# A change to a kernel

A Trainium2 kernel in raw Bass. Each change is traced through the code before it is run; then its result is given, and at the end why.

## The inputs

From the reference program:

~~~python
kernel_name = 'mk_recurrent_d1_jaxref_r8_2b962f'
~~~

The reference program's inputs, by name, type and shape:

~~~text
L0_attn_x: float32 [16, 256, 128]
L0_attn_wq: float32 [32, 4, 4]
L0_attn_wk: float32 [32, 4, 4]
L0_attn_wv: float32 [32, 4, 4]
L0_attn_wi: float32 [4, 384]
L0_attn_bi: float32 [4]
L0_attn_wf: float32 [4, 384]
L0_attn_bf: float32 [4]
L0_attn_ln_w: float32 [128]
L0_ffn_router_w: float32 [128, 8]
L0_ffn_router_b: float32 [8]
L0_ffn_w1: float32 [8, 128, 1024]
L0_ffn_b1: float32 [8, 1024]
L0_ffn_w2: float32 [8, 512, 128]
L0_ffn_b2: float32 [8, 128]
~~~

## The kernel

This version passes the check below. Parts that the changes do not touch are left out, as marked.

~~~python
import itertools
from contextlib import ExitStack
import concourse.bass as bass
from concourse import mybir
F32 = mybir.dt.float32
F32R = mybir.dt.float32r
BF16 = mybir.dt.bfloat16
I32 = mybir.dt.int32
ALU = mybir.AluOpType
ACT = mybir.ActivationFunctionType
AX = mybir.AxisListType
P = 128
def mlstm_moe_block(nc, x, wq, wk, wv, wi, bi, wf, bf, ln_w, router_w, router_b, w1, b1, w2, b2, out):
    B, S, D = x.shape
    NTOK = B * S
    T = NTOK // P
    NH = bi.shape[0]
    DH = D // NH
    DA = DH + 1
    E = w1.shape[0]
    H2 = w1.shape[2]
    HID = H2 // 2
    HC = HID // P
    R = B * NH
    NBLK = T + E - 1
    NX = 4
    CH = 3
    assert NBLK % CH == 0 and S == 2 * P and D == P and R == 64
    NCH = NBLK // CH
    XG = 8
    TG = T // XG
    NV = (T + 2) // 3
    DVE_VL = (3, 5, 7, 8, 10)
    GS = 8
    FORGET = 3
    PICK_BANK = (2, 3, 3, 4)
    PICK_COL = (0, 0, S, 0)
    NBS = B // 4
    RIGHTS = {0: ((1, 2), (1, 3))}
    RIGHTS.update({b: ((2 + (b - 1) // 4, (b - 1) % 4),) for b in range(1, 4 * (NBS - 2) + 1)})
    NEG = -1.0e30
    GROUPS = [(0, 4), (4, 4), (8, 4), (12, 4)]
    NPC = 8
    TP = T // NPC
    NSTEPS = 25
    SQUARES_AT = {1: (0, 1), 8: (2,), 9: (3,), 16: (4,), 17: (5,), 24: (6,), 25: (7,)}
    SCAT_AT = [0, 0] + [b for b in range(2, 14) for _ in range(2 if b in (2, 3, 4, 5, 7, 9) else 3)]
    assert len(SCAT_AT) == T
    GT = 8
    EPS_LN = 1e-5
    EPS_N = 1e-8
    NL = E + 2 * NH
    VL = D + NL
    BIG = 3.0e38
    xs_dram = nc.dram_tensor("xs_sorted", (NBLK * P, D), F32).ap()
    y_dram = nc.dram_tensor("y_tokens", (NTOK, D), F32).ap()
    nrow_dram = nc.dram_tensor("negated_rows", (E, H2), F32).ap()
    x_t = x.rearrange("b (k p) d -> p (b k) d", p=P)
    y_t = y_dram.rearrange("(b p k) d -> p b (k d)", p=P, k=2)
    x_pairs = x.rearrange("b (p k) d -> p b (k d)", k=2)
    out_t = out.rearrange("b (p k) d -> p b (k d)", k=2)
    ctx = ExitStack()
    with ctx:
        def sb(name, shape, dt=F32):
            return ctx.enter_context(nc.sbuf_tensor(name, shape, dt))
        def sem(name):
            return ctx.enter_context(nc.semaphore(name))
        x_sb = sb("x_sb", [P, T, D])
        xn = sb("xn", [P, T, D])
        xnT = sb("xnT", [P, NTOK])
        u_all = sb("u_all", [P, T, NH, DA])
        w1_sb = sb("w1_sb", [P, E, H2])
        yg = w1_sb[:, :, :].rearrange("p e h -> p (e h)")[:, 0:T * D].rearrange("p (t d) -> p t d", d=D)
        wc = sb("wc", [P, 3, H2])
        xsT = sb("xsT", [P, 2, D])
        w2_sb = sb("w2_sb", [P, E * HC * D])
        xs_sb = sb("xs_sb", [P, NX, CH, D])
        ident = sb("ident", [P, P])
        ident_bf = sb("ident_bf", [P, P], BF16)
        tril = sb("tril", [P, P], BF16)
        ones_bf = sb("ones_bf", [P, P], BF16)
        zeros = sb("zeros", [P, S])
# ... lines 83 to 96 left out
        NR = 64
# ... lines 98 to 125 left out
        idx = sb("idx", [P, NBLK], I32)
# ... lines 127 to 154 left out
        ys_sb = ffn[:, 0:2 * CH * D].rearrange("p (i n d) -> p i n d", i=2, n=CH)
        yb = ffn[:, 6 * D:8 * D].rearrange("p (i d) -> p i d", i=2)
        sy = ffn[:, 8 * D:10 * D].rearrange("p (i d) -> p i d", i=2)
# ... lines 158 to 162 left out
        head_bank = ctx.enter_context(nc.psum_tensor("head_bank", [P, NH, 512], F32))
        bank = [ctx.enter_context(nc.psum_tensor(f"bank{i}", [P, 512], F32)) for i in (0, 1, 6, 7)]
        bank[2:2] = [head_bank[:, h, :] for h in range(NH)]
        xT_bank = [bank[i] for i in (0, 1, 6, 7)]
        def rows_bank(j):
            return bank[4][:, 0:P] if j >= 2 else bank[7][:, (2 + j) * P:(3 + j) * P]
# ... lines 169 to 171 left out
        s_yb = sem("s_yb")
        s_xna = sem("s_xna")
        s_xnp = sem("s_xnp")
        s_zero = sem("s_zero")
# ... lines 176 to 194 left out
        s_scat = sem("s_scat")
        s_bexp = sem("s_bexp")
        s_wc = sem("s_wc")
# ... lines 198 to 200 left out
        s_sc = sem("s_sc")
# ... lines 202 to 209 left out
        s_uu = sem("s_uu")
        s_yp = sem("s_yp")
        s_ye = sem("s_ye")
        s_yst = [sem(f"s_yst{i}") for i in range(NX)]
        s_yg = [sem(f"s_yg{i}") for i in range(NPC)]
        s_norm = sem("s_norm")
        s_sy = sem("s_sy")
        s_id = sem("s_id")
        s_fina = sem("s_fina")
        s_sum = sem("s_sum")
        s_sq = sem("s_sq")
        s_prod = sem("s_prod")
        s_out = sem("s_out")
# ... lines 223 to 258 left out
        s_idx = sem("s_idx")
# ... lines 260 to 265 left out
        s_ind = sem("s_ind")
        s_tri = sem("s_tri")
        s_cnt0 = sem("s_cnt0")
        s_maskc = sem("s_maskc")
        s_lc = sem("s_lc")
        s_uones = sem("s_uones")
        s_xone = sem("s_xone")
        s_xr = sem("s_xr")
        s_gamma = sem("s_gamma")
        NSMALL = 7
        block = ctx.enter_context(nc.Block())
        @block.sync
        def _(sp):
            def pairs_of(rows, g):
                return rows[:, g * TP:(g + 1) * TP, :].rearrange("p (b k) d -> p b (k d)", k=2)
            for i in range(XG):
                sp.dma_start(x_sb[:, i * TG:(i + 1) * TG, :], x_t[:, i * TG:(i + 1) * TG, :]).then_inc(s_x[i], 16)
            sp.dma_start(last_rows, w1[:, D - 1, :]).then_inc(s_lr, 16)
            for e in range(E):
                sp.dma_start(w1_sb[:, e, :], w1[e]).then_inc(s_w1, 16)
            sp.wait_ge(s_neg, 1)
            sp.dma_start(nrow_dram, last_rows).then_inc(s_nr, 16)
            blank = b2_sb[:, :, :].rearrange("p e d -> p (e d)")
            rows_of_p = xs_dram.rearrange("(p n) d -> p (n d)", p=P)
            whole = NBLK * D // (E * D)
            sp.wait_ge(s_pz, 1)
            sp.dma_start(rows_of_p[:, 0:whole * E * D].rearrange("p (n c) -> p n c", n=whole),
                         blank.unsqueeze(1).to_broadcast([P, whole, E * D])).then_inc(s_fill, 16)
            sp.dma_start(rows_of_p[:, whole * E * D:NBLK * D], blank[:, 0:NBLK * D - whole * E * D]).then_inc(s_fill, 16)
            sp.wait_ge(s_w1, 16 * E)
            sp.dma_start(w1_sb[P - 1:P, :, :], b1.unsqueeze(0)).then_inc(s_b1, 16)
            sp.wait_ge(s_sc, 6)
            sp.dma_start(w2_sb[:, :].rearrange("p (e c d) -> p e c d", e=E, c=HC),
                         w2.rearrange("e (c p) d -> p e c d", p=P)).then_inc(s_w2, 16)
            sp.wait_ge(s_fill, 32)
            sp.dma_start(b2_sb[:, :, :], b2.partition_broadcast(P)).then_inc(s_w2, 16)
            sp.wait_ge(s_scat, 16 * T)
            for c in range(NCH):
                if c >= NX:
                    sp.wait_ge(s_xsp, (c - NX + 1) * CH)
                    sp.wait_ge(s_idx, c - NX + 1)
                sp.dma_start(xs_sb[:, c % NX, :, :],
                             xs_dram[c * CH * P:(c + 1) * CH * P, :].rearrange("(n p) d -> p n d", p=P)).then_inc(s_xs[c % NX], 16)
                if c == NX + 1:
                    sp.wait_ge(s_sc, B)
                    for g in range(NPC):
                        sp.dma_start(pairs_of(x_sb, g), x_pairs[:, g * TP // 2:(g + 1) * TP // 2, :]).then_inc(s_xr, 16)
            for i in range(NX):
                sp.wait_ge(s_yst[i], 16 * CH * len(range(i, NCH, NX)))
            for g in range(NPC):
                sp.dma_start(pairs_of(yg, g), y_t[:, g * TP // 2:(g + 1) * TP // 2, :]).then_inc(s_yg[g], 16)
            for g in range(NPC):
                sp.wait_ge(s_fina, g + 1)
                sp.dma_start(out_t[:, g * TP // 2:(g + 1) * TP // 2, :], pairs_of(yg, g)).then_inc(s_out, 16)
            sp.wait_ge(s_out, 16 * NPC)
        @block.gpsimd
        def _(pool):
            pool.memset(zeros[:, :], 0.0).then_inc(s_zero, 1)
            pool.memset(ident[:, :], 0.0).then_inc(s_const, 1)
            pool.memset(block4[:, :], 1.0).then_inc(s_const, 1)
            pool.memset(center[:, :, :], -1.0 / DH).then_inc(s_const, 1)
            pool.wait_ge(s_const, 3)
            pool.affine_select(out=ident[:, :], in_=ident[:, :], compare_op=ALU.not_equal, fill=1.0,
                               base=0, pattern=[[-1, P]], channel_multiplier=1).then_inc(s_const, 1)
            b4 = block4[:, :].rearrange("p (g o) -> p g o", o=4)
# ... lines 331 to 343 left out
            for n in (2, 0, 1):
                pool.tensor_tensor(natbd[:, n, :].rearrange("p (g i) -> p g i", i=4),
                                   block4[:, :].rearrange("p (g i) -> p g i", i=4),
                                   nat[:, n, :].unsqueeze(1).to_broadcast([P, P // 4, 4]), ALU.mult).then_inc(s_nat, 1)
            def normalised(g):
                pool.wait_ge(s_rsq, g + 1)
                for t in (GS * g + 3, GS * g + 6, GS * g + 7):
                    pool.tensor_scalar(xn[:, t, :], x_sb[:, t, :], rstd[:, t:t + 1], nmr[:, t:t + 1],
                                       ALU.mult, ALU.add).then_inc(s_xnp, 1)
            normalised(0)
            pool.wait_ge(s_pz, 2)
            for x in range(2):
                for n in range(3):
                    q0 = 12 * x + 4 * n
                    cells = pick[:, :, n, :].rearrange("p j (i q) -> p j i q", q=32)[:, :, :, q0:q0 + NH]
                    pool.tensor_copy(cells, ident[:, R * x:R * (x + 1)].rearrange("p (h j i) -> p j i h", h=NH, i=4)).then_inc(s_pick, 1)
            pool.memset(u_all[:, :, :, 0:1], 1.0).then_inc(s_uones, 1)
            pool.memset(triones[:, :], 1.0).then_inc(s_tri, 1)
            pool.memset(maskn[:, :, :], 0.0).then_inc(s_maskc, 1)
# ... lines 363 to 371 left out
            pool.iota(desc8[:, :], [[-1, E]], base=E, channel_multiplier=0,
                      allow_small_or_imprecise_dtypes=True).then_inc(s_cnt0, 1)
            pool.iota(blk_start[:, :], [[P, NBLK]], base=0, channel_multiplier=0,
                      allow_small_or_imprecise_dtypes=True).then_inc(s_cnt0, 1)
            pool.iota(blk_pos[:, :], [[P, NBLK]], base=0, channel_multiplier=1,
                      allow_small_or_imprecise_dtypes=True).then_inc(s_cnt0, 1)
            normalised(2)
            pool.wait_ge(s_maskc, 1)
            pool.affine_select(out=maskn[:, :, :], in_=maskn[:, :, :], compare_op=ALU.is_ge, fill=NEG,
                               base=0, pattern=[[0, NH], [1, P]], channel_multiplier=-1).then_inc(s_maskc, 1)
            pool.tensor_copy(ident_bf[:, :], ident[:, :]).then_inc(s_maskc, 1)
            normalised(3)
            pool.memset(xsT[:, :, :], 1.0).then_inc(s_xone, 1)
            pool.wait_ge(s_small, 16 * 4)
            pool.tensor_scalar(gamma[:, :], gamma[:, :], 1.0, None, ALU.add).then_inc(s_gamma, 1)
            last_of_head = gamma[:, :].rearrange("p (h d) -> p h d", h=NH)[:, :, DH - 1:DH]
            pool.wait_ge(s_gamma, 1)
            pool.tensor_scalar(last_of_head, last_of_head, -1.0, None, ALU.mult).then_inc(s_gamma, 1)
            pool.wait_ge(s_nr, 16)
            pool.wait_ge(s_w1, 16 * E)
# ... lines 392 to 394 left out
            pool.wait_ge(s_xT, T // 4)
            pool.iota(xn[:, :, D - 1:D].bitcast(I32), [[P, T], [0, 1]], base=0, channel_multiplier=1).then_inc(s_id, 1)
            pool.wait_ge(s_id, 1)
            pool.wait_ge(s_fill, 32)
            pool.wait_ge(s_pos, 1)
            for t in range(T):
                if SCAT_AT[t] != (SCAT_AT[t - 1] if t else 0):
                    pool.wait_ge(s_sc, SCAT_AT[t])
                pool.indirect_dma_start(xs_dram, bass.IndirectOffsetOnAxis(ap=pos[:, t:t + 1], axis=0),
                                        xn[:, t, :], None).then_inc(s_scat, 16)
            for j in range(NBLK):
                pool.wait_ge(s_ye, j + 1)
                pool.wait_ge(s_idx, j // CH + 1)
                pool.indirect_dma_start(y_dram, bass.IndirectOffsetOnAxis(ap=idx[:, j:j + 1], axis=0),
                    ys_sb[:, j // CH % 2, j % CH, :], None, bounds_check=NTOK - 1, oob_is_err=False).then_inc(s_yst[j // CH % NX], 16)
        @block.scalar
        def _(act):
            act.dma_start(nat[:, 2, :], wv.rearrange("h o i -> (h o) i")).then_inc(s_wsmall, 16)
            act.dma_start(gates_raw[0:NH, :], wf).then_inc(s_wsmall, 16)
            act.dma_start(gates_raw[NH:2 * NH, :], wi).then_inc(s_wsmall, 16)
            act.dma_start(wvl[:, D:D + E], router_w).then_inc(s_wsmall, 16)
            act.dma_start(nat[:, 0, :], wq.rearrange("h o i -> (h o) i")).then_inc(s_wsmall, 16)
            act.dma_start(nat[:, 1, :], wk.rearrange("h o i -> (h o) i")).then_inc(s_wsmall, 16)
            def rsqrt_start(g):
                gt = slice(GS * g, GS * (g + 1))
                act.wait_ge(s_var, g + 1)
                act.activation(ra[:, gt], veps[:, gt], ACT.Sqrt).then_inc(s_y0, 1)
            def normalised(g):
                act.wait_ge(s_rsq, g + 1)
                for t in (GS * g + 1, GS * g + 2, GS * g + 5):
                    act.activation(xn[:, t, :], x_sb[:, t, :], ACT.Identity, scale=rstd[:, t:t + 1],
                                   bias=nmr[:, t:t + 1]).then_inc(s_xna, 1)
            def xT_copy(q):
                act.wait_ge(s_xT, q + 1)
                act.activation(xnT[:, q * 512:(q + 1) * 512], xT_bank[q % 4][:, :], ACT.Copy).then_inc(s_xTe, 1)
            def evac_vl(c):
                n = min(3, T - 3 * c)
                act.wait_ge(s_vl, c + 1)
                src = bank[2 + c % 4][:, 0:n * VL].rearrange("p (t c) -> p t c", c=VL)
                act.activation(lgt[:, 3 * c:3 * c + n, :], src[:, :, D:VL], ACT.Copy)
                act.activation(u_all[:, 3 * c:3 * c + n, :, 1:DH],
                               src[:, :, 0:D].rearrange("p t (h d) -> p t h d", h=NH)[:, :, :, 0:DH - 1], ACT.Copy).then_inc(s_vla, 1)
            act.preload_act_table_set("sqrt_and_others")
            rsqrt_start(0)
# ... lines 439 to 442 left out
            act.wait_ge(s_wT, 1)
            act.activation(wvl[:, 0:D], bank[4][:, P:2 * P], ACT.Copy).then_inc(s_wts, 1)
            act.activation(wvl[:, D + E:VL], bank[4][:, 2 * P:2 * P + 2 * NH], ACT.Copy).then_inc(s_wts, 1)
            act.activation(wqk[:, :], bank[4][:, 0:P], ACT.Copy, scale=float(DH) ** -0.5).then_inc(s_wts, 1)
            rsqrt_start(1)
            xT_copy(0)
# ... lines 449 to 451 left out
            act.wait_ge(s_lr, 16)
            act.activation(last_rows, last_rows, ACT.Copy, scale=-1.0).then_inc(s_neg, 1)
            rsqrt_start(2)
            xT_copy(2)
# ... lines 456 to 469 left out
            def evac_q(c):
                act.wait_ge(s_q, c + 1)
                act.activation(q_all[:, c * 512:(c + 1) * 512], xT_bank[c % 4][:, :], ACT.Copy).then_inc(s_qe, 1)
            act.wait_ge(s_f, 1)
            act.activation(f_abs, f_tok, ACT.Abs).then_inc(s_e, 1)
# ... lines 475 to 480 left out
            act.wait_ge(s_gg2, 1)
            act.activation(gs[:, 0, :], bank[5][0:R, 0:S], ACT.Copy).then_inc(s_gs, 1)
            act.wait_ge(s_grest, 1)
            act.activation(gs[:, 1, :], grest, ACT.Copy).then_inc(s_gs, 1)
            evac_q(4)
            evac_q(5)
            def pick_copy(j, n):
                act.wait_ge(s_picked, j + 1)
                act.activation(sel[:, j:j + n, :].rearrange("p j s -> p (j s)"), bank[2 + j][:, 0:n * S], ACT.Copy).then_inc(s_sel, 1)
            def right_rows(j, h):
                act.activation(right[:, h, j, :], sel[:, j, :], ACT.Identity, scale=rmask[:, 0, h:h + 1],
                               bias=rmask[:, 1, h:h + 1]).then_inc(s_rt, 1)
# ... lines 493 to 498 left out
            act.wait_ge(s_picked, 3)
            act.activation(sel[:, 3, :], bank[4][:, 0:S], ACT.Copy).then_inc(s_seld, 1)
            act.wait_ge(s_sel, 2)
            def forget_row():
                act.wait_ge(s_fd, 1)
                act.activation(fdiff, fdiff, ACT.Exp).then_inc(s_flr, 1)
            def decay(b, m):
                act.wait_ge(s_ld, 3 * b + m + 1)
                if b >= 2:
                    act.wait_ge(s_cm, 2 * (b - 1))
                act.activation(dm[:, b % 2, :, m, :], bank[(3 * b + m) % 2][:, :].rearrange("p (h t) -> p h t", h=NH),
                               ACT.Exp).then_inc(s_dm, 1)
            def evac_u(b):
                act.wait_ge(s_ut, b + 1)
                if b >= 1:
                    act.wait_ge(s_o, b)
                act.activation(uTs[:, :], bank[6][:, 0:S], ACT.Copy).then_inc(s_ute, 1)
            def outputs(b):
                act.wait_ge(s_o, b + 1)
                if b == FORGET:
                    act.activation(tm[:, :, :], bank[7][:, 3 * P:3 * P + 2 * R].rearrange("p (k r) -> p k r", k=2), ACT.Copy).then_inc(s_tm, 1)
                act.activation(u_all[:, 2 * b:2 * b + 2, :, 0:DH],
                               bank[7][:, 0:2 * D].rearrange("p (k h d) -> p k h d", k=2, h=NH), ACT.Copy).then_inc(s_oe, 1)
            def copy_w(j):
                e = act.value_load(bexp_i[0:1, j:j + 1], min_val=0, max_val=E - 1)
                if j >= 3:
                    act.wait_ge(s_h, j - 2)
                act.activation(wc[:, j % 3, HID:H2], w1_sb[:, bass.ds(e, 1), HID:H2], ACT.Copy).then_inc(s_wc, 1)
            def evac_xs(j):
                act.wait_ge(s_xsp, j + 1)
                if j >= 2:
                    act.wait_ge(s_h, j - 1)
                act.activation(xsT[0:P - 1, j % 2, :], bank[4][0:P - 1, 0:P], ACT.Copy).then_inc(s_xse, 1)
            def first_xs():
                act.wait_ge(s_xone, 1)
                act.wait_ge(s_xsp, 2)
                act.activation(xsT[0:P - 1, :, :].rearrange("p j t -> p (j t)"), bank[7][0:P - 1, 2 * P:4 * P], ACT.Copy).then_inc(s_xse, 2)
            def squares(i):
                g, half = i // 2, i % 2
                b0, nb = GROUPS[g]
                t0 = half * GT // 2
                act.wait_ge(s_ut, B)
                act.wait_ge(s_lc, (b0 + nb) // 2)
                if g >= 2:
                    act.wait_ge(s_norm, NSTEPS * (g - 1))
                act.activation(sqs[g % 2][:, t0:t0 + GT // 2, :, :],
                               u_all[:, 2 * b0 + t0:2 * b0 + t0 + GT // 2, :, 1:DA], ACT.Square).then_inc(s_sq, 1)
            def gate(j):
                act.wait_ge(s_hg, j + 1)
                if j >= 2:
                    act.wait_ge(s_uu, j - 1)
                act.activation(sg[:, j % 2, :, :].rearrange("p c t -> p (c t)"), bank[2 * (j % 2) + 1][:, :],
                               ACT.Sigmoid).then_inc(s_th, 1)
            def sigmoid(j):
                act.wait_ge(s_yb, j + 1)
                if j >= 2:
                    act.wait_ge(s_ye, j - 1)
                act.activation(sy[:, j % 2, :], yb[:, j % 2, :], ACT.Sigmoid).then_inc(s_sy, 1)
            decay(0, 0)
            decay(0, 1)
# ... lines 559 to 602 left out
                    sigmoid(j - 2)
                if 1 <= j < NBLK:
                    gate(j)
                if j == 1:
                    outputs(B - 1)
                if j >= 2 and j != NBLK - 1:
                    sigmoid(j - 2)
                for i in SQUARES_AT.get(j, ()):
                    squares(i)
            for g in range(NPC):
                act.wait_ge(s_sum, g + 1)
                act.activation(yg[:, g * TP:(g + 1) * TP, :], bank[g][:, :].rearrange("p (t d) -> p t d", d=D), ACT.Copy).then_inc(s_fina, 1)
        @block.vector
        def _(dve):
            chain = [0]
            def link(ins, fill=None):
                chain[0] += 1
                ins.then_inc(s_chain, 1)
                if fill:
                    nxt = next(fill, None)
                    if nxt is not None:
                        chain[0] += 1
                        nxt.then_inc(s_chain, 1)
                dve.wait_ge(s_chain, chain[0])
            def rsqrt_steps(v, n):
                a, b, y, y2 = ra[:, 0:n], rb_[:, 0:n], ry[:, 0:n], ry2[:, 0:n]
                yield dve.tensor_scalar(a.bitcast(I32), v.bitcast(I32), 1, None, ALU.logical_shift_right)
                yield dve.tensor_scalar(y.bitcast(I32), a.bitcast(I32), -1.0, float(0x5F3759DF), ALU.mult, ALU.add)
                for _ in range(3):
                    yield dve.tensor_tensor(a, y, y, ALU.mult)
                    yield dve.scalar_tensor_tensor(b, a, -0.5, v, ALU.mult, ALU.mult)
                    yield dve.scalar_tensor_tensor(y2, b, 1.5, y, ALU.add, ALU.mult)
                    y, y2 = y2, y
                return y
            def stats_of(g, t0, t1):
                for t in range(GS * g + t0, GS * g + t1):
                    if t % TG == 0:
                        dve.wait_ge(s_x[t // TG], 16)
                    last = dve.bn_stats(stats[:, t, :], x_sb[:, t, :])
                return last
            def variance(g):
                gt = slice(GS * g, GS * (g + 1))
                for t in range(GS * g, GS * (g + 1)):
                    last = dve.bn_aggr(mv[:, t, :], stats[:, t, :])
                link(last)
                dve.tensor_scalar(veps[:, gt], mv[:, gt, 1], EPS_LN, None, ALU.add).then_inc(s_var, 1)
            def newton(g):
                gt = slice(GS * g, GS * (g + 1))
                dve.wait_ge(s_var, g + 1)
                dve.wait_ge(s_y0, g + 1)
                link(dve.reciprocal(ry[:, gt], ra[:, gt]))
                link(dve.tensor_tensor(rb_[:, gt], ry[:, gt], ry[:, gt], ALU.mult))
                link(dve.scalar_tensor_tensor(ry2[:, gt], rb_[:, gt], -0.5, veps[:, gt], ALU.mult, ALU.mult))
                link(dve.scalar_tensor_tensor(rstd[:, gt], ry2[:, gt], 1.5, ry[:, gt], ALU.add, ALU.mult))
                dve.scalar_tensor_tensor(nmr[:, gt], mv[:, gt, 0], -1.0, rstd[:, gt], ALU.mult, ALU.mult).then_inc(s_rsq, 1)
                dve.wait_ge(s_rsq, g + 1)
            def normalised(g):
                for t in (GS * g, GS * g + 4):
                    dve.tensor_scalar(xn[:, t, :], x_sb[:, t, :], rstd[:, t:t + 1], nmr[:, t:t + 1],
                                      ALU.mult, ALU.add).then_inc(s_xn, 1)
            def evac_vl(c):
                n = min(3, T - 3 * c)
                dve.wait_ge(s_vl, c + 1)
                src = bank[2 + c % 4][:, 0:n * VL].rearrange("p (t c) -> p t c", c=VL)
                dve.tensor_copy(lgt[:, 3 * c:3 * c + n, :], src[:, :, D:VL])
                dve.tensor_copy(u_all[:, 3 * c:3 * c + n, :, 1:DH],
                                src[:, :, 0:D].rearrange("p t (h d) -> p t h d", h=NH)[:, :, :, 0:DH - 1]).then_inc(s_vld, 1)
# ... lines 670 to 704 left out
            def route():
                yield dve.tensor_tensor(lg[:, :, :], lgt[:, :, 0:E], rb_sb[:, 0:E].unsqueeze(1).to_broadcast([P, T, E]), ALU.add)
                yield dve.tensor_reduce(rmax[:, :], lg[:, :, :], AX.X, ALU.max)
                yield dve.tensor_tensor(r1[:, :, :], lg[:, :, :], rmax[:, :].unsqueeze(2).to_broadcast([P, T, E]), ALU.is_equal)
                yield dve.tensor_tensor(lg[:, :, :], r1[:, :, :], desc8[:, :].unsqueeze(1).to_broadcast([P, T, E]), ALU.mult)
                yield dve.tensor_reduce(rmax[:, :], lg[:, :, :], AX.X, ALU.max)
# ... lines 711 to 763 left out
            def positions():
                dve.tensor_tensor(pos3[:, :, :], rank.rearrange("p (e t) -> p e t", e=E),
                                  edelta[:, :].unsqueeze(2).to_broadcast([P, E, T]), ALU.add).then_inc(s_rank, 1)
                dve.wait_ge(s_rank, 1)
                yield dve.tensor_tensor(pos3[:, :, :], pos3[:, :, :], oh[:, :, :], ALU.mult)
                yield dve.tensor_reduce(posf[:, :], pos3[:, :, :].rearrange("p e t -> p t e"), AX.X, ALU.add)
                dve.tensor_copy(pos[:, :], posf[:, :]).then_inc(s_pos, 1)
# ... lines 771 to 782 left out
            def copy_w(j):
                e = dve.value_load(bexp_i[0:1, j:j + 1], min_val=0, max_val=E - 1)
                if j >= 3:
                    dve.wait_ge(s_h, j - 2)
                dve.tensor_copy(wc[:, j % 3, 0:HID], w1_sb[:, bass.ds(e, 1), 0:HID]).then_inc(s_wv, 1)
            def weigh(b):
                dve.wait_ge(s_sc, b + 1)
                if b >= 2:
                    dve.wait_ge(s_ut, b - 1)
                for m0, m1 in ((0, 2), (2, 3)):
                    dve.wait_ge(s_dm, 3 * b + m1)
                    dve.tensor_tensor(cm[:, b % 2, :, m0:m1, :], dm[:, b % 2, :, m0:m1, :],
                                      head_bank[:, :, m0 * P:m1 * P].rearrange("p h (m t) -> p h m t", t=P), ALU.mult).then_inc(s_cm, 1)
            def left_rows(b):
                if b >= 4:
                    dve.wait_ge(s_ld, 3 * (b - 3))
                dve.tensor_scalar(left[:, b % 4, :], sel[:, b // 4, :], lmask[:, 0, b % 4:b % 4 + 1],
                                  lmask[:, 1, b % 4:b % 4 + 1], ALU.mult, ALU.add).then_inc(s_lf, 1)
            def last_columns(b):
                dve.wait_ge(s_oe, b + 2)
                rows = u_all[:, 2 * b:2 * b + 4, :, :]
                dve.tensor_reduce(rows[:, :, :, DH], rows[:, :, :, 1:DH], AX.X, ALU.add).then_inc(s_lc, 1)
# ... lines 805 to 830 left out
            def normalise(g):
# ... lines 832 to 848 left out
                yield dve.tensor_tensor(ssum[:, 0:n], ssum[:, 0:n], rden[:, 0:n], ALU.mult)
                yield dve.tensor_scalar(veps[:, 0:n], ssum[:, 0:n], EPS_LN, None, ALU.add)
                y = yield from rsqrt_steps(veps[:, 0:n], n)
                yield dve.tensor_tensor(coef[:, 0:n], y, rden[:, 0:n], ALU.mult)
                for a, b in halves:
                    yield dve.tensor_tensor(sq[:, a:b, :, :], uv[:, a:b, :, :],
                                            coef[:, a * NH:b * NH].rearrange("p (t h) -> p t h", h=NH).unsqueeze(3).to_broadcast([P, b - a, NH, DH]),
                                            ALU.mult)
                dve.wait_ge(s_gamma, 2)
                for a, b in halves:
                    last = dve.tensor_tensor(uv[:, a:b, :, :], sq[:, a:b, :, :],
                                             gamma[:, :].rearrange("p (h d) -> p h d", h=NH).unsqueeze(1).to_broadcast([P, b - a, NH, DH]),
                                             ALU.mult)
                    yield last
            def normalise_all(groups):
                for g in groups:
                    yield from normalise(g)
            def step(steps, count=1):
                for _ in range(count):
                    dve.wait_ge(s_norm, norms[0])
                    ins = next(steps, None)
                    if ins is None:
                        return False
                    norms[0] += 1
                    ins.then_inc(s_norm, 1)
                return True
            norms = [0]
            def finish():
                for g in range(NPC):
                    ts = slice(g * TP, (g + 1) * TP)
                    y = yg[:, ts, :]
                    hd = "p t (h d) -> p t h d"
                    dve.wait_ge(s_yg[g], 16)
                    dve.wait_ge(s_norm, NSTEPS * len(GROUPS))
                    dve.tensor_tensor(y.rearrange(hd, h=NH), y.rearrange(hd, h=NH), u_all[:, ts, :, 1:DA],
                                      ALU.mult).then_inc(s_prod, 1)
            def product(j):
                dve.wait_ge(s_th, j + 1)
                dve.wait_ge(s_h, j + 1)
                if j >= 2:
                    dve.wait_ge(s_yp, j - 1)
                flat = "p c t -> p (c t)"
                dve.tensor_tensor(uT[:, j % 2, :, :].rearrange(flat), bank[2 * (j % 2)][:, :], sg[:, j % 2, :, :].rearrange(flat),
                                  ALU.mult).then_inc(s_uu, 1)
            def add_bias(j):
                e = dve.value_load(bexp_i[0:1, j:j + 1], min_val=0, max_val=E - 1)
                dve.wait_ge(s_yp, j + 1)
                if j >= 2:
                    dve.wait_ge(s_ye, j - 1)
                dve.tensor_tensor(yb[:, j % 2, :].unsqueeze(1), bank[6 + j % 2][:, 0:D].unsqueeze(1), b2_sb[:, bass.ds(e, 1), :], ALU.add).then_inc(s_yb, 1)
            def silu(j):
                dve.wait_ge(s_yb, j + 1)
                dve.wait_ge(s_sy, j + 1)
                c = j // CH - 2
                if c >= 0 and j % CH == 0:
                    dve.wait_ge(s_yst[c % NX], 16 * CH * (c // NX + 1))
                dve.tensor_tensor(ys_sb[:, (j // CH) % 2, j % CH, :], sy[:, j % 2, :], yb[:, j % 2, :], ALU.mult).then_inc(s_ye, 1)
            def token_index(c):
                dve.wait_ge(s_xs[c % NX], 16 * (c // NX + 1))
                dve.tensor_tensor(idx[:, CH * c:CH * (c + 1)], xs_sb[:, c % NX, :, D - 1].bitcast(I32), past_i[:, CH * c:CH * (c + 1)],
                                  ALU.bitwise_or).then_inc(s_idx, 1)
            attention()
            dve.wait_ge(s_w2, 32)
            normals = normalise_all(range(len(GROUPS)))
            for j in range(NBLK + 2):
                if 1 <= j < NBLK - 1:
                    if j >= 2:
                        copy_w(j + 1)
                        step(normals)
                if j >= NBLK - 1:
                    silu(j - 2)
                if 1 <= j < NBLK:
                    product(j)
                    if j == 1:
                        last_columns(B - 2)
                    else:
                        step(normals)
                if j % CH == 1 and j < NBLK:
                    token_index(j // CH)
                if 1 <= j <= NBLK:
                    add_bias(j - 1)
                if 2 <= j < NBLK - 1:
                    silu(j - 2)
                    step(normals)
            while step(normals):
                pass
            finish()
        @block.tensor
        def _(pe):
            def keep_warm(n, b):
                for _ in range(n):
                    pe.matmul(bank[b][:, 0:S], zeros[:, 0:P], zeros[:, :], start=True, stop=True)
            def transposes(q):
                if q >= 4:
                    pe.wait_ge(s_xTe, q - 3)
                if q in (2, 4):
                    keep_warm(1, (0, 1, 6, 7)[q % 4])
                pe.wait_ge(s_xn, q + 1)
                pe.wait_ge(s_xna, 3 * (q // 2) + (3 if q % 2 else 2))
                pe.wait_ge(s_xnp, 3 * (q // 2) + (3 if q % 2 else 1))
                for i in range(4):
                    last = pe.transpose(xT_bank[q % 4][:, i * P:(i + 1) * P], xn[:, 4 * q + i, :], ident[:, :])
                last.then_inc(s_xT, 1)
            def vl_free(c):
                if c in DVE_VL:
                    pe.wait_ge(s_vld, DVE_VL.index(c) + 1)
                else:
                    pe.wait_ge(s_vla, c - len([i for i in DVE_VL if i < c]) + 1)
            def values(q):
                pe.wait_ge(s_xTe, q + 1)
                for t in range(4 * q, 4 * q + 4):
                    c = t // 3
                    if t % 3 == 0 and c >= 4:
                        vl_free(c - 4)
                    last = pe.matmul(bank[2 + c % 4][:, t % 3 * VL:(t % 3 + 1) * VL], xnT[:, t * P:(t + 1) * P], wvl[:, :],
                                     start=True, stop=True)
                    if t % 3 == 2 or t == T - 1:
                        last.then_inc(s_vl, 1)
            pe.wait_ge(s_zero, 1)
            keep_warm(12, 7)
            pe.wait_ge(s_wsmall, 16 * 6)
# ... lines 970 to 973 left out
            for n in range(3):
                last = pe.matmul(bank[4][:, 2 * P:2 * P + 2 * NH], gates_raw[:, n * D:(n + 1) * D], ident[0:2 * NH, 0:2 * NH],
                                 start=(n == 0), stop=(n == 2))
            last.then_inc(s_wT, 1)
            keep_warm(2, 7)
            transposes(0)
# ... lines 980 to 986 left out
            def queries(c):
                if c >= 4:
                    pe.wait_ge(s_qe, c - 3)
                else:
                    pe.wait_ge(s_xTe, T // 4)
                pe.matmul(xT_bank[c % 4][:, :], wqk[:, :], xnT[:, c * 512:(c + 1) * 512], start=True, stop=True).then_inc(s_q, 1)
            for c in range(4):
                queries(c)
# ... lines 995 to 1022 left out
            pe.matmul(bank[7][:, 0:E * T], ones_bf[:, :], ohc[:, 0:E * T], start=False, stop=True)
            pe.matmul(bank[7][:, E * T:E * T + E + 1], ones_bf[:, :], ohc[:, 0:E * T + 1:T], start=True, stop=True).then_inc(s_cnt, 1)
            queries(6)
            def rowsT(j):
                if j % CH == 0:
                    pe.wait_ge(s_xs[j // CH % NX], 16 * (j // CH // NX + 1))
                if j >= 3:
                    pe.wait_ge(s_xse, j)
                pe.transpose(rows_bank(j), xs_sb[:, j // CH % NX, j % CH, 0:D], ident[:, :]).then_inc(s_xsp, 1)
            def log_decay(b, m):
                n = 3 * b + m
# ... lines 1034 to 1049 left out
                pe.matmul(bank[n % 2][:, :], left[:, b % 4, s0:s0 + P], right[:, :, j, t0:t0 + P],
                          start=(m == 1), stop=True).then_inc(s_ld, 1)
            def scores(b):
                pe.wait_ge(s_qe, b // 2 + 1)
                if b >= 1:
                    pe.wait_ge(s_cm, 2 * b)
                for k in range(2):
                    for h in range(NH):
                        hs = slice(h * DH, (h + 1) * DH)
                        last = pe.matmul(head_bank[:, h, 2 * k * P:(2 + k) * P], xnT[hs, b * S + k * P:b * S + (k + 1) * P],
                                         q_all[hs, b * S + k * P:(b + 1) * S], start=True, stop=True)
                last.then_inc(s_sc, 1)
            def values_sum(b):
                if b >= 1:
                    pe.wait_ge(s_ute, b)
                else:
                    pe.wait_ge(s_qe, 7)
                for k in range(2):
                    pe.wait_ge(s_cm, 2 * b + k + 1)
                    for h in range(NH):
                        last = pe.matmul(bank[6][h * DH:(h + 1) * DH, k * P:S], u_all[:, 2 * b + k, h, 0:DH],
                                         cm[:, b % 2, h, 2 * k:2 + k, :].rearrange("p m t -> p (m t)"),
                                         start=(k == 0), stop=(k == 1))
                last.then_inc(s_ut, 1)
            def token_rows(b):
                pe.wait_ge(s_ute, b + 1)
# ... lines 1076 to 1083 left out
                for k in range(2):
                    last = pe.transpose(bank[7][:, k * P:(k + 1) * P], uTs[:, k:S:2], ident[:, :])
                last.then_inc(s_o, 1)
            def hidden(j):
                pe.wait_ge(s_xse, j + 1)
                pe.wait_ge(s_wc, j + 1)
                if j >= 2:
                    pe.wait_ge(s_uu, j - 1)
                for k, done in ((1, s_hg), (0, s_h)):
                    if k == 0:
                        pe.wait_ge(s_wv, j + 1)
                    for c in range(HC):
                        m = (k * HC + c) * P
                        last = pe.matmul(bank[2 * (j % 2) + k][:, c * P:(c + 1) * P], wc[:, j % 3, m:m + P],
                                         xsT[:, j % 2, :], start=True, stop=True)
                    last.then_inc(done, 1)
            def down(j, e):
                pe.wait_ge(s_uu, j + 1)
                if j >= 2:
                    pe.wait_ge(s_yb, j - 1)
                for c in range(HC):
                    last = pe.matmul(bank[6 + j % 2][:, 0:D], uT[:, j % 2, c, :], w2_sb[:, bass.ds(e * (HC * D) + c * D, D)],
                                     start=(c == 0), stop=(c == HC - 1))
                last.then_inc(s_yp, 1)
            pe.wait_ge(s_maskc, 3)
            pe.wait_ge(s_uones, 1)
# ... lines 1110 to 1149 left out
                if j < NBLK:
                    hidden(j)
                if j == 1:
                    token_rows(B - 1)
                    pe.wait_ge(s_ute, B)
                if j == 2:
                    pe.wait_ge(s_oe, B)
                if j >= 1:
                    down(j - 1, pe.value_load(bexp_i[0:1, j - 1:j], min_val=0, max_val=E - 1))
            pe.wait_ge(s_uu, NBLK)
            pe.wait_ge(s_xr, 16 * NPC)
            pe.wait_ge(s_yb, NBLK)
            for g in range(NPC):
                pe.matmul(bank[g][:, :], ident[:, :], x_sb[:, g * TP:(g + 1) * TP, :], start=True, stop=False)
            for g in range(NPC):
                pe.wait_ge(s_prod, g + 1)
                pe.matmul(bank[g][:, :], ident[:, :], yg[:, g * TP:(g + 1) * TP, :], start=False, stop=True).then_inc(s_sum, 1)
_INS = ["L0_attn_x", "L0_attn_wq", "L0_attn_wk", "L0_attn_wv", "L0_attn_wi", "L0_attn_bi", "L0_attn_wf", "L0_attn_bf",
        "L0_attn_ln_w", "L0_ffn_router_w", "L0_ffn_router_b", "L0_ffn_w1", "L0_ffn_b1", "L0_ffn_w2", "L0_ffn_b2"]
def kernel(**inputs):
    import numpy as _np
    import concourse.bacc as _bacc
    from concourse import mybir as _mybir
    from concourse.bass_utils import run_bass_kernel_spmd as _run
    nc = _bacc.Bacc("TRN2", target_bir_lowering=False, num_devices=1)
    arrays, args = {}, []
    for name in _INS:
        a = _np.ascontiguousarray(inputs[name])
        arrays[f"in_{name}"] = a
        args.append(nc.dram_tensor(f"in_{name}", a.shape, _mybir.dt.from_np(a.dtype), kind="ExternalInput").ap())
    shape = tuple(inputs["L0_attn_x"].shape)
    out = nc.dram_tensor("out_x", shape, _mybir.dt.float32, kind="ExternalOutput").ap()
    mlstm_moe_block(nc, *args, out)
    r = _run(nc, [arrays], core_ids=[0])
    return r.results[0]["out_x"]
~~~

## The check

Each version is built for the chip and then run in the instruction-level simulator with its race detector on. The run must end, and the outputs must be finite and agree with the reference within bounds. A version can fail by a data race, a semaphore race, a deadlock, NaN or inf, wrong values, a read of memory that it has not written, or a refusal by the build. The simulator fills memory that was never written with NaN and refuses most reads of bytes that still belong to an earlier tile. The race detector takes semaphore waits and drains, with what follows from them, as order. Queue order serves between TensorE's matmuls and transposes, except in the row-tile case below; on another engine it does not order a compute instruction's write after an earlier compute instruction's read, whatever the distance. It also counts as data races, when nothing orders them, two engines on one PSUM bank and 32-partition quadrant, reads included; two matmuls from different row tiles of one tiling mode into one bank and quadrant; and two Pool instructions in which different Q7 cores both read or both write the same 16 partitions, the cores being counted from each operand's start partition. A wait on an engine's compute instruction covers its earlier compute instructions. Most reads of SBUF or PSUM bytes last written under another tensor's name are refused, padding included.

## Change 1, to the kernel above

~~~diff
--- before.py
+++ after.py
@@ -43,7 +43,19 @@
     NPC = 8
     TP = T // NPC
     NSTEPS = 25
-    SQUARES_AT = {1: (0, 1), 8: (2,), 9: (3,), 16: (4,), 17: (5,), 24: (6,), 25: (7,)}
+    SQUARES_AT = {1: (0, 1), 7: (2,), 8: (3,), 12: (4,), 13: (5,), 18: (6,), 19: (7,)}
+    LATE = 9
+    JL = NBLK - LATE
+    CL = JL // CH
+    SOLO = 34
+    PRODUCTS_AT = {33: (0, 1, 2), 34: (3, 4), 35: (5, 6), 36: (7,)}
+    ADDS_AT = {34: (1,), 35: (3,), 36: (5, 6), 37: (7,)}
+    POOL_ADDS = (0, 2, 4)
+    JOINS_AT = {37: (0, 1), 38: (2,), 39: (3, 4), 40: (5, 6, 7, 8)}
+    TOKENS_AT = {CH * c + 1: (c,) for c in range(CL - 1)}
+    TOKENS_AT.update({26: (9, 10), 27: (11,), 28: (12,)})
+    GATHERS_AT = {27: (0,), 28: (1,), 29: (2, 3, 4)}
+    assert JL % CH == 0
     SCAT_AT = [0, 0] + [b for b in range(2, 14) for _ in range(2 if b in (2, 3, 4, 5, 7, 9) else 3)]
     assert len(SCAT_AT) == T
     GT = 8
@@ -54,6 +66,9 @@
     BIG = 3.0e38
     xs_dram = nc.dram_tensor("xs_sorted", (NBLK * P, D), F32).ap()
     y_dram = nc.dram_tensor("y_tokens", (NTOK, D), F32).ap()
+    sx_dram = nc.dram_tensor("s_and_x", (NTOK, 2 * D), F32).ap()
+    sx_t = sx_dram.rearrange("(b p k) c -> b p k c", p=P, k=2)
+    out_rows = out.rearrange("b s d -> (b s) d")
     nrow_dram = nc.dram_tensor("negated_rows", (E, H2), F32).ap()
     x_t = x.rearrange("b (k p) d -> p (b k) d", p=P)
     y_t = y_dram.rearrange("(b p k) d -> p b (k d)", p=P, k=2)
@@ -70,7 +85,10 @@
         xnT = sb("xnT", [P, NTOK])
         u_all = sb("u_all", [P, T, NH, DA])
         w1_sb = sb("w1_sb", [P, E, H2])
-        yg = w1_sb[:, :, :].rearrange("p e h -> p (e h)")[:, 0:T * D].rearrange("p (t d) -> p t d", d=D)
+        yg = xnT[:, :].rearrange("p (t d) -> p t d", d=D)
+        u_flat = u_all[:, :, :, :].rearrange("p t h c -> p (t h c)")
+        gx = u_flat[:, 0:LATE * 2 * D].rearrange("p (i c) -> p i c", c=2 * D)
+        lz = u_flat[:, LATE * 2 * D:LATE * 3 * D].rearrange("p (i d) -> p i d", d=D)
         wc = sb("wc", [P, 3, H2])
         xsT = sb("xsT", [P, 2, D])
         w2_sb = sb("w2_sb", [P, E * HC * D])
@@ -272,6 +290,13 @@
         s_xone = sem("s_xone")
         s_xr = sem("s_xr")
         s_gamma = sem("s_gamma")
+        s_yz = sem("s_yz")
+        s_sx = sem("s_sx")
+        s_gx = [sem(f"s_gx{i}") for i in range(LATE)]
+        s_late = sem("s_late")
+        s_finv = sem("s_finv")
+        s_finp = sem("s_finp")
+        s_fin = sem("s_fin")
         NSMALL = 7
         block = ctx.enter_context(nc.Block())
         @block.sync
@@ -299,6 +324,15 @@
                          w2.rearrange("e (c p) d -> p e c d", p=P)).then_inc(s_w2, 16)
             sp.wait_ge(s_fill, 32)
             sp.dma_start(b2_sb[:, :, :], b2.partition_broadcast(P)).then_inc(s_w2, 16)
+            sp.wait_ge(s_zero, 1)
+            sp.wait_ge(s_sc, 9)
+            sp.dma_start(y_dram.rearrange("(p n) d -> p (n d)", p=P).rearrange("p (m c) -> p m c", c=S),
+                         zeros[:, :].unsqueeze(1).to_broadcast([P, T * D // S, S])).then_inc(s_yz, 16)
+            def s_rows(g):
+                sp.wait_ge(s_norm, NSTEPS * (g + 1))
+                b0, nb = GROUPS[g]
+                for b in range(b0, b0 + nb):
+                    sp.dma_start(sx_t[b][:, :, 0:D], xn[:, 2 * b:2 * b + 2, :]).then_inc(s_sx, 16)
             sp.wait_ge(s_scat, 16 * T)
             for c in range(NCH):
                 if c >= NX:
@@ -310,14 +344,24 @@
                     sp.wait_ge(s_sc, B)
                     for g in range(NPC):
                         sp.dma_start(pairs_of(x_sb, g), x_pairs[:, g * TP // 2:(g + 1) * TP // 2, :]).then_inc(s_xr, 16)
+                if c == NX + 3:
+                    sp.wait_ge(s_xr, 16 * NPC)
+                    for b in range(B):
+                        sp.dma_start(sx_t[b][:, :, D:2 * D], x_sb[:, 2 * b:2 * b + 2, :]).then_inc(s_sx, 16)
+                if c in (6, 8, 10, 12):
+                    s_rows((c - 6) // 2)
             for i in range(NX):
-                sp.wait_ge(s_yst[i], 16 * CH * len(range(i, NCH, NX)))
+                sp.wait_ge(s_yst[i], 16 * CH * len(range(i, CL, NX)))
             for g in range(NPC):
                 sp.dma_start(pairs_of(yg, g), y_t[:, g * TP // 2:(g + 1) * TP // 2, :]).then_inc(s_yg[g], 16)
             for g in range(NPC):
-                sp.wait_ge(s_fina, g + 1)
+                if g in POOL_ADDS:
+                    sp.wait_ge(s_finp, POOL_ADDS.index(g) + 1)
+                else:
+                    sp.wait_ge(s_finv, g + 1 - len([i for i in POOL_ADDS if i < g]))
                 sp.dma_start(out_t[:, g * TP // 2:(g + 1) * TP // 2, :], pairs_of(yg, g)).then_inc(s_out, 16)
             sp.wait_ge(s_out, 16 * NPC)
+            sp.wait_ge(s_fin, 16 * LATE)
         @block.gpsimd
         def _(pool):
             pool.memset(zeros[:, :], 0.0).then_inc(s_zero, 1)
@@ -402,11 +446,40 @@
                     pool.wait_ge(s_sc, SCAT_AT[t])
                 pool.indirect_dma_start(xs_dram, bass.IndirectOffsetOnAxis(ap=pos[:, t:t + 1], axis=0),
                                         xn[:, t, :], None).then_inc(s_scat, 16)
-            for j in range(NBLK):
+            def gather(i):
+                pool.wait_ge(s_idx, (JL + i) // CH + 1)
+                pool.indirect_dma_start(gx[:, i, :], None, sx_dram, bass.IndirectOffsetOnAxis(ap=idx[:, JL + i:JL + i + 1], axis=0),
+                    bounds_check=NTOK - 1, oob_is_err=False).then_inc(s_gx[i], 16)
+            def add_x(g):
+                ts = slice(g * TP, (g + 1) * TP)
+                pool.wait_ge(s_xr, 16 * NPC)
+                pool.wait_ge(s_prod, g + 1)
+                pool.tensor_tensor(yg[:, ts, :], yg[:, ts, :], x_sb[:, ts, :], ALU.add).then_inc(s_finp, 1)
+            pool.drain()
+            pool.wait_ge(s_yz, 16)
+            for j in range(JL):
+                if j in (6, 12, 18, 24):
+                    pool.drain()
                 pool.wait_ge(s_ye, j + 1)
                 pool.wait_ge(s_idx, j // CH + 1)
                 pool.indirect_dma_start(y_dram, bass.IndirectOffsetOnAxis(ap=idx[:, j:j + 1], axis=0),
                     ys_sb[:, j // CH % 2, j % CH, :], None, bounds_check=NTOK - 1, oob_is_err=False).then_inc(s_yst[j // CH % NX], 16)
+                for i in GATHERS_AT.get(j, ()):
+                    pool.wait_ge(s_norm, NSTEPS * len(GROUPS))
+                    pool.wait_ge(s_sx, 16 * 2 * B)
+                    gather(i)
+            add_x(0)
+            gather(5)
+            add_x(2)
+            gather(6)
+            add_x(4)
+            gather(7)
+            gather(8)
+            pool.wait_ge(s_out, 16 * NPC)
+            for i in range(LATE):
+                pool.wait_ge(s_late, i + 1)
+                pool.indirect_dma_start(out_rows, bass.IndirectOffsetOnAxis(ap=idx[:, JL + i:JL + i + 1], axis=0),
+                    lz[:, i, :], None, bounds_check=NTOK - 1, oob_is_err=False).then_inc(s_fin, 16)
         @block.scalar
         def _(act):
             act.dma_start(nat[:, 2, :], wv.rearrange("h o i -> (h o) i")).then_inc(s_wsmall, 16)
@@ -523,7 +596,8 @@
                 e = act.value_load(bexp_i[0:1, j:j + 1], min_val=0, max_val=E - 1)
                 if j >= 3:
                     act.wait_ge(s_h, j - 2)
-                act.activation(wc[:, j % 3, HID:H2], w1_sb[:, bass.ds(e, 1), HID:H2], ACT.Copy).then_inc(s_wc, 1)
+                h0 = 0 if j >= SOLO else HID
+                act.activation(wc[:, j % 3, h0:H2], w1_sb[:, bass.ds(e, 1), h0:H2], ACT.Copy).then_inc(s_wc, 1)
             def evac_xs(j):
                 act.wait_ge(s_xsp, j + 1)
                 if j >= 2:
@@ -609,9 +683,6 @@
                     sigmoid(j - 2)
                 for i in SQUARES_AT.get(j, ()):
                     squares(i)
-            for g in range(NPC):
-                act.wait_ge(s_sum, g + 1)
-                act.activation(yg[:, g * TP:(g + 1) * TP, :], bank[g][:, :].rearrange("p (t d) -> p t d", d=D), ACT.Copy).then_inc(s_fina, 1)
         @block.vector
         def _(dve):
             chain = [0]
@@ -855,8 +926,9 @@
                                             coef[:, a * NH:b * NH].rearrange("p (t h) -> p t h", h=NH).unsqueeze(3).to_broadcast([P, b - a, NH, DH]),
                                             ALU.mult)
                 dve.wait_ge(s_gamma, 2)
+                dve.wait_ge(s_scat, 16 * T)
                 for a, b in halves:
-                    last = dve.tensor_tensor(uv[:, a:b, :, :], sq[:, a:b, :, :],
+                    last = dve.tensor_tensor(xn[:, 2 * b0 + a:2 * b0 + b, :].rearrange("p t (h d) -> p t h d", h=NH), sq[:, a:b, :, :],
                                              gamma[:, :].rearrange("p (h d) -> p h d", h=NH).unsqueeze(1).to_broadcast([P, b - a, NH, DH]),
                                              ALU.mult)
                     yield last
@@ -873,15 +945,21 @@
                     ins.then_inc(s_norm, 1)
                 return True
             norms = [0]
-            def finish():
-                for g in range(NPC):
-                    ts = slice(g * TP, (g + 1) * TP)
-                    y = yg[:, ts, :]
-                    hd = "p t (h d) -> p t h d"
-                    dve.wait_ge(s_yg[g], 16)
-                    dve.wait_ge(s_norm, NSTEPS * len(GROUPS))
-                    dve.tensor_tensor(y.rearrange(hd, h=NH), y.rearrange(hd, h=NH), u_all[:, ts, :, 1:DA],
-                                      ALU.mult).then_inc(s_prod, 1)
+            def piece_product(g):
+                ts = slice(g * TP, (g + 1) * TP)
+                dve.wait_ge(s_yg[g], 16)
+                dve.wait_ge(s_norm, NSTEPS * len(GROUPS))
+                dve.tensor_tensor(yg[:, ts, :], yg[:, ts, :], xn[:, ts, :], ALU.mult).then_inc(s_prod, 1)
+            def piece_add(g):
+                ts = slice(g * TP, (g + 1) * TP)
+                dve.wait_ge(s_xr, 16 * NPC)
+                dve.wait_ge(s_prod, g + 1)
+                dve.tensor_tensor(yg[:, ts, :], yg[:, ts, :], x_sb[:, ts, :], ALU.add).then_inc(s_finv, 1)
+            def join(i):
+                dve.wait_ge(s_gx[i], 16)
+                dve.wait_ge(s_ye, JL + i + 1)
+                link(dve.tensor_tensor(lz[:, i, :], lz[:, i, :], gx[:, i, 0:D], ALU.mult))
+                dve.tensor_tensor(lz[:, i, :], lz[:, i, :], gx[:, i, D:2 * D], ALU.add).then_inc(s_late, 1)
             def product(j):
                 dve.wait_ge(s_th, j + 1)
                 dve.wait_ge(s_h, j + 1)
@@ -900,9 +978,12 @@
                 dve.wait_ge(s_yb, j + 1)
                 dve.wait_ge(s_sy, j + 1)
                 c = j // CH - 2
-                if c >= 0 and j % CH == 0:
+                if c >= 0 and j % CH == 0 and j < JL:
                     dve.wait_ge(s_yst[c % NX], 16 * CH * (c // NX + 1))
-                dve.tensor_tensor(ys_sb[:, (j // CH) % 2, j % CH, :], sy[:, j % 2, :], yb[:, j % 2, :], ALU.mult).then_inc(s_ye, 1)
+                if j == JL:
+                    dve.wait_ge(s_norm, NSTEPS * len(GROUPS))
+                gated = ys_sb[:, (j // CH) % 2, j % CH, :] if j < JL else lz[:, j - JL, :]
+                dve.tensor_tensor(gated, sy[:, j % 2, :], yb[:, j % 2, :], ALU.mult).then_inc(s_ye, 1)
             def token_index(c):
                 dve.wait_ge(s_xs[c % NX], 16 * (c // NX + 1))
                 dve.tensor_tensor(idx[:, CH * c:CH * (c + 1)], xs_sb[:, c % NX, :, D - 1].bitcast(I32), past_i[:, CH * c:CH * (c + 1)],
@@ -911,10 +992,10 @@
             dve.wait_ge(s_w2, 32)
             normals = normalise_all(range(len(GROUPS)))
             for j in range(NBLK + 2):
-                if 1 <= j < NBLK - 1:
-                    if j >= 2:
+                if 2 <= j < NBLK - 1:
+                    if j + 1 < SOLO:
                         copy_w(j + 1)
-                        step(normals)
+                    step(normals)
                 if j >= NBLK - 1:
                     silu(j - 2)
                 if 1 <= j < NBLK:
@@ -922,17 +1003,20 @@
                     if j == 1:
                         last_columns(B - 2)
                     else:
-                        step(normals)
-                if j % CH == 1 and j < NBLK:
-                    token_index(j // CH)
+                        step(normals, 2)
+                for c in TOKENS_AT.get(j, ()):
+                    token_index(c)
                 if 1 <= j <= NBLK:
                     add_bias(j - 1)
                 if 2 <= j < NBLK - 1:
                     silu(j - 2)
                     step(normals)
-            while step(normals):
-                pass
-            finish()
+                for g in PRODUCTS_AT.get(j, ()):
+                    piece_product(g)
+                for g in ADDS_AT.get(j, ()):
+                    piece_add(g)
+                for i in JOINS_AT.get(j, ()):
+                    join(i)
         @block.tensor
         def _(pe):
             def keep_warm(n, b):
@@ -1090,7 +1174,7 @@
                 if j >= 2:
                     pe.wait_ge(s_uu, j - 1)
                 for k, done in ((1, s_hg), (0, s_h)):
-                    if k == 0:
+                    if k == 0 and j < SOLO:
                         pe.wait_ge(s_wv, j + 1)
                     for c in range(HC):
                         m = (k * HC + c) * P
@@ -1156,14 +1240,6 @@
                     pe.wait_ge(s_oe, B)
                 if j >= 1:
                     down(j - 1, pe.value_load(bexp_i[0:1, j - 1:j], min_val=0, max_val=E - 1))
-            pe.wait_ge(s_uu, NBLK)
-            pe.wait_ge(s_xr, 16 * NPC)
-            pe.wait_ge(s_yb, NBLK)
-            for g in range(NPC):
-                pe.matmul(bank[g][:, :], ident[:, :], x_sb[:, g * TP:(g + 1) * TP, :], start=True, stop=False)
-            for g in range(NPC):
-                pe.wait_ge(s_prod, g + 1)
-                pe.matmul(bank[g][:, :], ident[:, :], yg[:, g * TP:(g + 1) * TP, :], start=False, stop=True).then_inc(s_sum, 1)
 _INS = ["L0_attn_x", "L0_attn_wq", "L0_attn_wk", "L0_attn_wv", "L0_attn_wi", "L0_attn_bi", "L0_attn_wf", "L0_attn_bf",
         "L0_attn_ln_w", "L0_ffn_router_w", "L0_ffn_router_b", "L0_ffn_w1", "L0_ffn_b1", "L0_ffn_w2", "L0_ffn_b2"]
 def kernel(**inputs):
~~~

### Trace

1. The hunks in order.
- Constants: `SQUARES_AT` earlier; `LATE=9`, `JL`, `CL`, `SOLO=34` and schedule tables.
- DRAM: new `sx_dram` (NTOK, 2D), views `sx_t`, `out_rows`.
- `yg` moves from `w1_sb` to `xnT`; `gx`, `lz` are views of `u_all`.
- 15 new semaphores.
- SP: zero fill of `y_dram` (`s_yz`), `s_rows`, x halves of `sx_dram` (`s_sx`), new out waits, `s_fin`.
- Pool: drains, `gather`, `add_x`, 30 scatters instead of 39, late scatter to `out_rows`.
- ACT: full-width `copy_w` from block 34; `s_fina` tail removed.
- DVE: `normalise` ends in `xn`; `piece_product`, `piece_add`, `join`; `silu` writes `lz` from block 30; steps and tokens rescheduled.
- PE: no `s_wv` wait from block 34; final matmuls removed.

2. Numbers. `len(SCAT_AT)` is 2 + 6·2 + 6·3 = 32 = T, so B=16, NTOK=4096, NH=4, DH=32, DA=33. `JOINS_AT` ends at 40 = NBLK+1, which gives NBLK=39, E=8, NCH=13, JL=30, CL=10. `u_all` holds 32·4·33 = 4224 words per partition; `gx` takes 0..2303, `lz` 2304..3455. `yg` needs 4096 words, exactly `xnT`. All views keep their tensor's name. SBUF does not grow.

3. Steps of `normalise`. From j=2 DVE takes 1+2+1 = 4 steps per trip, so 4(j-1) after trip j. Step 25 falls at j=8, 50 and 51 in the product part of j=14, 75 at the third step of j=20, 100 at the end of j=26. Nothing is left for the deleted `while step(normals)`.

4. Do the squares arrive in time? Group 1 starts at j=8 after `product(8)`; ACT does `squares(2)` at 7 and `squares(3)` at the end of its trip 8. On printed lines ACT trip 8 needs `gate(8)` (already required by `product(8)`) and `sigmoid(6)`, whose `s_yb` 7 came from `add_bias(6)` at DVE j=7. No cycle shows. Group 2 starts at j=14, squares at 12 and 13, waiting `s_norm` 25 (j=8). Group 3 starts at j=20, squares at 18 and 19, waiting 50 (j=14). The body of `normalise` and part of the ACT loop are left out.

5. SP waits in the chunk loop. `s_rows(0)` after chunk 6 needs 25 (j=8); chunks 0..6 cover blocks up to 20. `s_rows(1)` after chunk 8 needs 50 (j=14); loaded blocks reach 26. `s_rows(2)` after chunk 10 needs 75 (j=20); loaded to 32. `s_rows(3)` follows the last load. None holds back a chunk that DVE needs to reach the step.

6. `token_index` order. Chunks 0..8 at j=1..25; then 9 and 10 at 26, 11 at 27, 12 at 28. Load of chunk 12 waits `s_xsp` 27 and `s_idx` 9; the ninth index is at j=25 and transpose 26 precedes hidden(26), already consumed by `product(26)`. Chunk 11 waits `s_idx` 8 (j=22). So `s_xs[0] >= 64` at j=28 is met.

7. Writing `xn`. Its earlier readers are PE transposes and the Pool scatters; the iota wrote column D-1. `dve.wait_ge(s_scat, 16 * T)` waits for the full 512 of 32 DMAs, which themselves follow `s_id` and `s_xT`. The Trainium skill states that only the full DMA count proves landing; this is the full count. All 128 columns are rewritten, so the token ids vanish.

8. Does the row layout agree? `uTs[:, k:S:2]` puts token 2p+k of batch b at `[p, 2b+k]`. `sx_t` is `(b p k)`, as `x_pairs` and `y_t` are. The reloaded `x_sb` has the same layout. The x half waits `s_xr` 128, then 16 DMAs; s half 4·4 = 16 DMAs. Sum 32·16 = 512 = `16 * 2 * B`.

9. `y_dram`. The fill is [128,16,256] words = the whole tensor; it waits `s_zero`. Pool waits `s_yz` 16 before its first scatter. The load of `yg` waits `s_yst`: 3, 3, 2, 2 chunks of three, all 30 scatters. Rows of late tokens read zero, which is written memory.

10. Overwriting `xnT` with `yg`: SP has passed `s_sc` B, the last PE read of `xnT`; `scores(14)` waits `s_qe` 8, so every query matmul came before. PE matmuls complete in program order by the Trainium skill's account. This holds.

11. `gx` and `lz` over `u_all`. Pool waits `s_norm` 100 before gather 0; DVE waits 100 at `silu(30)` (j=32). `squares` waited `s_ut` B, covering PE's reads, and `last_columns(14)` waits `s_oe` 16, covering ACT's writes. Could a gather skip padding rows and leave NaN? Column 0 was set to one, columns 0..31 rewritten by `outputs`, column 32 by `last_columns`: all bytes were written and the later scatter skips those rows by the same `bounds_check`.

12. Pool order. At Pool j=27 the scatter needs `s_ye` 28 (`silu(27)`, DVE j=29); then it waits `s_sx`, which rests on SP and DVE j=26 only. Index need: gather 0 wants `s_idx` 11 (j=26), gather 8 wants 13 (j=28). `add_x(0)` needs `s_prod` 1 from DVE j=33, which needs `s_yg[0]`, which needs the 30 scatters, all issued earlier on Pool, the last after `silu(29)` at j=31. `add_x(4)` needs `s_prod` 5 (j=34). Gathers 5 and 6 stand between the adds, 7 and 8 follow `add_x(4)`, all before the joins of 40. No cycle. Operands are SBUF, fp32, starting at partition 0 on each, so each Q7 core keeps its own partitions.

13. Why is there no `s_yst` wait in `silu` for j≥30? Blocks 30..38 do not touch `ys_sb`; each has its own `lz` slot. `join(i)` waits `s_gx[i]` and `s_ye` 31+i: at j=37 i=0,1; at 40 i=8 needs 39, and `silu(38)` runs at the start of j=40. Multiply and add are parted by `link`.

14. `wc` from 34. DVE now copies 3..33, so `s_wv` ends at 34, which hidden(33) wants. ACT's full copy of 34 waits `s_h` 32, the end of hidden(31), which covers slot 34%3=1 and, through PE's `s_wv` wait, the older DVE write. PE waits `s_wc` before both halves. `w1_sb` is no longer overwritten.

15. Output. DVE adds come in order 1,3,5,6,7; SP expects `s_finv` 1,2,3,4,5 for them, and `s_finp` 1,2,3 for 0,2,4. Each add waits `s_xr` and its `s_prod`. Pool waits `s_out` 128 before writing `out_rows`, so no write over write is left open; SP ends on `s_fin` 144 = 16·9.

16. Removed blocks. PE's tail took `s_uu`, `s_xr`, `s_yb` and `s_prod`; the x wait reappears in the adds, and the banks have no new user. ACT's tail took `s_sum` only. The `pool.drain()` calls wait on nothing that waits on Pool's later work.

17. Weighing: no printed access is left unordered and every count is reached. The riskiest access is the gather into `gx` over live `u_all`, closed by `pool.wait_ge(s_norm, NSTEPS * len(GROUPS))` with `s_sx` at its full count. The residual risk lies in the unseen loop lines and `normalise`. The forecast is a pass.

Verdict before the run: it passes the check (chance of passing: 80 in 100).

### Result

The version passed the check. It also gave the right result on a Trainium2 chip.

## Why change 1 passed

A near version failed with a semaphore race:

~~~text
SemaphoreRace: DVE (I-4342) waits for semaphore $228 s_gx >= 48, which can be met by Pool (I-553) (incremented it to 48) and also by Pool (I-590) (incremented it to 144): on hardware the wait may pass after either.
~~~

From that version to this one:

~~~diff
--- before.py
+++ after.py
@@ -293,5 +293,5 @@
         s_yz = sem("s_yz")
         s_sx = sem("s_sx")
-        s_gx = sem("s_gx")
+        s_gx = [sem(f"s_gx{i}") for i in range(LATE)]
         s_late = sem("s_late")
         s_finv = sem("s_finv")
@@ -450,5 +450,5 @@
                 pool.wait_ge(s_idx, (JL + i) // CH + 1)
                 pool.indirect_dma_start(gx[:, i, :], None, sx_dram, bass.IndirectOffsetOnAxis(ap=idx[:, JL + i:JL + i + 1], axis=0),
-                    bounds_check=NTOK - 1, oob_is_err=False).then_inc(s_gx, 16)
+                    bounds_check=NTOK - 1, oob_is_err=False).then_inc(s_gx[i], 16)
             def add_x(g):
                 ts = slice(g * TP, (g + 1) * TP)
@@ -957,5 +957,5 @@
                 dve.tensor_tensor(yg[:, ts, :], yg[:, ts, :], x_sb[:, ts, :], ALU.add).then_inc(s_finv, 1)
             def join(i):
-                dve.wait_ge(s_gx, 16 * (i + 1))
+                dve.wait_ge(s_gx[i], 16)
                 dve.wait_ge(s_ye, JL + i + 1)
                 link(dve.tensor_tensor(lz[:, i, :], lz[:, i, :], gx[:, i, 0:D], ALU.mult))
~~~

The place where this could most easily have broken is the count on the gathers. Pool starts nine `gather(i)` DMAs with no wait between one gather's completion and the next, and `join(i)` on DVE must know that its own slot `gx[:, i, :]` has landed.

The near version put all nine on one `s_gx` and waited `16 * (i + 1)`. The message shows the wait for 48, which is `join(2)`, met by the increment to 48 and also by one made by another Pool instruction that brought the semaphore to 144 = 16·9, the full count of nine gathers. So 48 does not say which gathers are in it; the second instruction is a later gather, since only `gather(i)` increments `s_gx`. The Trainium skill's DMA page states the rule: each engine of a DMA posts its own +1, DMAs finish independently, and with two in flight on one semaphore a later one can fill the count, so one semaphore is needed per in-flight slot.

In this version `.then_inc(s_gx[i], 16)` and `dve.wait_ge(s_gx[i], 16)` give each slot its own semaphore with a single incrementer, and 16 is its full count. The shared DMA counts that this change adds, `s_sx` at 512 and `s_fin` at 144, are waited only at their totals.

The trace in hindsight. Step 13 cites the deciding wait, "`join(i)` waits `s_gx[i]`", but does not ask what one shared semaphore would have done; step 17 names the gather into `gx` as riskiest, yet closes it on `s_norm` and `s_sx`, which order the gather's start and source, not its landing before `join`.

Step 3 recounted: "50 and 51 in the product part of j=14". After j=13 the count is 48; the single `step` gives 49, the product part gives 50 and 51. That is right. With 75 in the product part of j=20 (72, then 73, then 74 and 75), "75 at the third step of j=20" also holds.

Steps 3, 4 and 7 lean on left-out lines of `normalise`; the pass settles those for the simulator, and the chip gave the right result.

To carry over. When several DMAs that nothing orders are in flight and a consumer waits for each one separately, check that each has its own semaphore; a shared one is sound only when every increment that the wait does not count is ordered after the wait or after the increments that it counts, as when it is waited at the total of all DMAs started on it.
